# A change to a kernel

A Trainium2 kernel in raw Bass for eight cores. Each change is traced through the code before it is run; then its result is given, and at the end why.

## The inputs

From the reference program:

~~~python
kernel_name = 'mk_sandwich_d1_jaxref_1024_4cd6b0'
def setup_inputs(seed: int = 0):
    np.random.seed(seed)
    _w = jnp.asarray
    def _L0_attn_setup():
        import jax, jax.numpy as jnp
        import numpy as np
        B, N, QD = (4, 4096, 1024)
        HEADS, DIM_HEAD = (8, 64)
        HID = HEADS * DIM_HEAD
        SCALE = DIM_HEAD ** (-0.5)
        key = jax.random.key(seed)
        ks = jax.random.split(key, 6)
        s_in = 1.0 / np.sqrt(QD)
        s_h = 1.0 / np.sqrt(HID)
        return {'x': jax.random.normal(ks[0], (B, N, QD), dtype=jnp.float32), 'Wq': jax.random.uniform(ks[1], (QD, HID), jnp.float32, -s_in, s_in), 'Wk': jax.random.uniform(ks[2], (QD, HID), jnp.float32, -s_in, s_in), 'Wv': jax.random.uniform(ks[3], (QD, HID), jnp.float32, -s_in, s_in), 'Wo': jax.random.uniform(ks[4], (HID, QD), jnp.float32, -s_h, s_h), 'bo': jax.random.uniform(ks[5], (QD,), jnp.float32, -s_h, s_h)}
    _L0_attn_in = _L0_attn_setup()
    def _L0_ffn_setup():
        import jax, jax.numpy as jnp
        import numpy as np
        TOP_K = 2
        key = jax.random.key(seed)
        ks = jax.random.split(key, 8)
        B, S, D = (2, 2048, 1024)
        N_r, N_s = (16, 2)
        u = jax.random.normal(ks[0], (B, S, D), dtype=jnp.float32)
        centroids = jax.random.normal(ks[1], (N_r, D), dtype=jnp.float32)
        expert_biases = jnp.zeros((N_r,), dtype=jnp.float32)
        Wr = jax.random.normal(ks[2], (N_r, D, D), dtype=jnp.float32) * (1.0 / np.sqrt(D))
        br = jax.random.normal(ks[3], (N_r, D), dtype=jnp.float32) * 0.01
        Ws = jax.random.normal(ks[4], (N_s, D, D), dtype=jnp.float32) * (1.0 / np.sqrt(D))
        bs = jax.random.normal(ks[5], (N_s, D), dtype=jnp.float32) * 0.01
        return {'u': u, 'centroids': centroids, 'expert_biases': expert_biases, 'Wr': Wr, 'br': br, 'Ws': Ws, 'bs': bs}
    _L0_ffn_in = _L0_ffn_setup()
    _d = {
        "L0_attn_x": _L0_attn_in["x"],
        "L0_attn_Wq": _L0_attn_in["Wq"],
        "L0_attn_Wk": _L0_attn_in["Wk"],
        "L0_attn_Wv": _L0_attn_in["Wv"],
        "L0_attn_Wo": _L0_attn_in["Wo"],
        "L0_attn_bo": _L0_attn_in["bo"],
        "L0_ffn_centroids": _L0_ffn_in["centroids"],
        "L0_ffn_expert_biases": _L0_ffn_in["expert_biases"],
        "L0_ffn_Wr": _L0_ffn_in["Wr"],
        "L0_ffn_br": _L0_ffn_in["br"],
        "L0_ffn_Ws": _L0_ffn_in["Ws"],
        "L0_ffn_bs": _L0_ffn_in["bs"],
    }
    _x0 = _d["L0_attn_x"]
    _d["L0_attn_x"] = jax.random.normal(jax.random.fold_in(jax.random.key(seed), 1), (8, 4096, 1024), dtype=_x0.dtype)
    del _x0
    return _d
~~~

## The kernel

This version passes the check below. Parts that the changes do not touch are left out, as marked.

~~~python
from contextlib import contextmanager
import numpy as np
import ml_dtypes
import concourse.bass as bass
import concourse.mybir as mybir
from concourse.bass_utils import run_bass_kernel_spmd
F32 = mybir.dt.float32
BF16 = mybir.dt.bfloat16
U32 = mybir.dt.uint32
I32 = mybir.dt.int32
AF = mybir.ActivationFunctionType
ALU = mybir.AluOpType
AX = mybir.AxisListType
N_CORES = 8
NTOK = 4096
D = 1024
P = 128
NT = NTOK // P
# ... lines 19 to 23 left out
NE = 16
NSH = 2
EPS = 1e-5
CAP = NTOK // P
SURE = 2 * NTOK // P
NSLOT = 2 * NTOK // P + NE - 1
# ... lines 30 to 38 left out
class Queues:
    def __init__(self):
# ... lines 41 to 43 left out
        self.sem = {}
        self.seen = {}
# ... lines 46 to 48 left out
    def put(self, eng, key, fn, chan=None, n=1):
        chan, step = (chan, 16 * n) if chan else (eng, 1)
        self.count[chan] = self.count.get(chan, 0) + step
        assert key not in self.token, key
        self.token[key] = (chan, self.count[chan])
        self.lists[eng].append((fn, chan, step))
    def wait(self, e, *key):
        chan, value = self.token[key]
        mark = (self.now, chan)
        if self.seen.get(mark, 0) < value:
            self.seen[mark] = value
            e.wait_ge(self.sem[chan], value)
    def emit(self, eng, e):
        self.now = eng
        for fn, chan, step in self.lists[eng]:
# ... lines 64 to 66 left out
            if chan != eng:
                for one in done:
                    one.then_inc(self.sem[chan], 16)
            else:
                if done is not None:
                    done.then_inc(self.sem[chan], 1)
@contextmanager
def from_table(nc, e, prefix, tab, row, cols):
    first = nc.next_id()
    regs = [e.alloc_register(f"row{row}_{c}_{first}") for c, _ in cols]
    for reg, (c, _) in zip(regs, cols):
        e.reg_load(reg, tab[row:row + 1, c:c + 1])
    yield [(reg, e.snap(reg, donate=True).with_bounds(min_val=0, max_val=m)) for reg, (_, m) in zip(regs, cols)]
    for reg in regs:
        e.free_register(reg)
    for n in range(first, nc.next_id()):
        try:
            tmp = nc.lookup_reg(f"{prefix}_tmp_{n}")
        except ValueError:
            continue
        e.free_register(bass.RegisterHandle(name=tmp.name, engine=tmp.engine))
def build_nc():
    nc = bass.Bass("TRN2", target_bir_lowering=False)
# ... lines 90 to 110 left out
    yr = internal("yr", [NSLOT * P, D], F32)
    gtd = internal("gtd", [NE + NSH, NTOK], BF16)
    size = 212736
    base, _ = nc.bump_sbuf(size, "left", align_bytes=128)
    AT = nc.alloc_sbuf_tensor_at
    def at(name, shape, dt, off):
        return AT(name, shape, dt, offset=base + off)
    XH = 0
    WB = 131072
    V8 = WB + 3 * 16384
    CN = V8 + 8192
    xh = [at(f"xh{t}", [P, D], F32, XH + t * 4096) for t in range(NT)]
# ... lines 123 to 144 left out
    pos = const("pos", [P, 2 * NT], U32)
    gate = const("gate", [P, 2 * NT], F32)
    cA = const("cA", [P, NT], F32)
    nm2 = const("nm2", [P, NT], F32)
    rs2 = const("rs2", [P, NT], F32)
    nr2 = const("nr2", [P, NT], F32)
    eall = const("eall", [P, 2 * NT], F32)
    zidx = const("zidx", [P, NE + 1], U32)
    tabi = const("tabi", [P, 8], I32)
    bn = [const(f"bn{i}", [P, 12], F32) for i in range(2)]
    ag = [const(f"ag{i}", [P, 8], F32) for i in range(2)]
    lv = [const(f"lv{i}", [P, 4], F32) for i in range(2)]
    rs = [const(f"rs{i}", [P, 4], F32) for i in range(2)]
    nmk = [const(f"nmk{i}", [P, 4], F32) for i in range(2)]
    gmk = const("gmk", [P, 4], F32)
    dmk = const("dmk", [P, 4], F32)
    alk = const("alk", [P, 4], F32)
    sgk = [const(f"sgk{i}", [P, 4], F32) for i in range(2)]
    ssb = const("ssb", [P, 4], F32)
    nqm = [const(f"nqm{i}", [P, 8], F32) for i in range(2)]
    qsm = [const(f"qsm{i}", [P, 8], F32) for i in range(2)]
    rq = [const(f"rq{i}", [P, 8], F32) for i in range(2)]
    fb = [const(f"fb{i}", [P, 4], F32) for i in range(2)]
    sml = [const(f"sml{i}", [P, 16], F32) for i in range(2)]
    RO = cur[0]
    s4 = const("s4", [P, 64], F32)
    mx = const("mx", [P, 32], F32)
    mi = const("mi", [P, 32], U32)
    d4 = const("d4", [P, 68], F32)
    e4 = const("e4", [P, 68], F32)
    mf = const("mf", [P, 8], F32)
    oh = [const(f"oh{i}", [P, 64], F32) for i in range(2)]
    Mc = const("Mc", [P, 80], BF16)
    M4 = const("M4", [P, 64], BF16)
    rt1 = const("rt1", [P, 64], F32)
    rt2 = const("rt2", [P, 64], F32)
    Gb = const("Gb", [P, 64], BF16)
    assert cur[0] - RO >= 2 * D
    sm4 = const("sm4", [P, 4], F32)
    posf = const("posf", [P, 8], F32)
    TM = (cur[0] + 127) // 128 * 128
    assert TM + 17408 <= size, TM
    OV = RES * 4096
    xr = [at(f"xr{i}", [P, D], F32, OV + i * 4096) for i in range(4)]
    hT = [at(f"hT{i}", [P, 8 * 512], BF16, OV + 16384 + i * 8192) for i in range(2)]
    hb = [at(f"hb{i}", [P, D], BF16, OV + 32768 + i * 2048) for i in range(2)]
    ekT = [at(f"ekT{c}", [P, 512], BF16, OV + 36864 + c * 1024) for c in range(4)]
    ek = [at(f"ek{i}", [P, 1024], BF16, OV + 40960 + i * 2048) for i in range(2)]
    vb = [at(f"vb{i}", [P, 512], BF16, OV + 45056 + i * 1024) for i in range(4)]
    wqb = at("wqb", [P, 8 * HID], BF16, WB + 16384)
    wkb = at("wkb", [P, 8 * HID], BF16, WB + 24576)
    wob = at("wob", [P, 4 * D], BF16, WB + 24576)
    wvb = at("wvb", [P, 8 * HID], BF16, V8)
    Mb = at("Mb", [P, 4 * D], BF16, V8)
    qs = [at(f"qs{i}", [P, HID], F32, TM + i * 2048) for i in range(2)]
    qe = [at(f"qe{i}", [P, HID], F32, TM + 4096 + i * 2048) for i in range(2)]
    qn = [at(f"qn{i}", [P, HID], BF16, TM + 8192 + i * 1024) for i in range(2)]
    Esb = at("Esb", [P, 512], F32, TM + 10240)
    ctx = at("ctx", [P, 512], BF16, TM + 12288)
    ctxT = at("ctxT", [P, 512], BF16, TM + 13312)
    bo3 = at("bo3", [P, D], BF16, TM + 14336)
    bof = at("bof", [P, D], F32, WB + 32768)
    wsa = at("wsa", [P, D], F32, OV + 49152)
    wsb = at("wsb", [P, D], F32, OV + 53248)
    wsc = at("wsc", [P, D], BF16, OV + 57344)
    stg = [at(f"stg{i}", [P, QTR], BF16, OV + 59392 + i * 4096) for i in range(4)]
    qT = [at(f"qT{t}", [P, HID], BF16, WB + (t * 1024 if t < 16 else 32768 + (t - 16) * 1024))
          for t in range(NT)]
    ub = [at(f"ub{i}", [P, D], BF16, (WB + 16384 if i < 8 else TM + 4096 - 16384) + i * 2048) for i in range(NU)]
    uT = [at(f"uT{i}", [P, D], BF16, TM + i * 2048) for i in range(2)]
    gts = at("gts", [NE, 512], BF16, TM + 16384)
    ypos = at("ypos", [P, 2 * NT], U32, TM + 16384)
    yf = at("yf", [P, 2 * NT], F32, TM + 16640)
    zero = at("zero", [P, D], BF16, TM + 14336)
    wfull = at("wfull", [P, 3 * WSZ], BF16, WB)
    xs = [at(f"xs{i}", [P, D], BF16, V8 + i * 2048) for i in range(4)]
    xsT = [at(f"xsT{i}", [P, D], BF16, TM + i * 2048) for i in range(2)]
    ro = [at(f"ro{i}", [P, D], F32, TM + 4096 + i * 4096) for i in range(3)]
    rr = [at(f"rr{i}", [P, D], F32, WB + i * 4096) for i in range(5)]
    zo = [at(f"zo{i}", [P, D], F32, WB + 20480 + i * 4096) for i in range(2)]
# ... lines 225 to 231 stand in the diff
    pa = [PA(f"pa{i}", [P, 1024], F32) for i in range(2)]
    pm = [pa[0][:, 0:512], pa[0][:, 512:1024], pa[1][:, 0:512], pa[1][:, 512:1024]]
    pT = [PA(f"pT{i}", [P, 1024], BF16) for i in range(2)]
    pkf = PA("pkf", [P, 1024], F32)
    pK = [pkf[:, i * 512:(i + 1) * 512].bitcast(BF16) for i in range(2)]
    n16p = pkf[:, NB % 2 * 512 + 128:NB % 2 * 512 + 144]
    last_row = []
    Q = Queues()
    put, wait = Q.put, Q.wait
    class Ring:
        def __init__(self, n):
            self.n, self.users, self.rel = n, {}, []
        def take(self, key, release):
            k = len(self.rel)
            prev = self.rel[k - self.n] if k >= self.n else None
            self.rel.append(release)
            self.users[key] = (k % self.n, prev)
        def bank(self, key):
            return self.users[key][0]
        def free(self, e, key):
            prev = self.users[key][1]
            if prev is not None:
                wait(e, *prev)
    rT = Ring(2)
    rM = Ring(4)
    def setup():
        put("S", ("sq",), lambda e: [e.dma_start(out=sq[:], in_=sq_in[:])], "d_sq")
        for t in range(8):
            X(t)
        def v0(e):
            e.memset(epsc[:], EPS)
            e.memset(ones16[:], 1.0)
            e.memset(Mc[:], 0.0)
            return e.memset(ctx[:], 0.0)
        put("V", ("set",), v0)
        put("G", ("wk",), lambda e: (wait(e, "X", 0), [e.dma_start(out=wkb[:], in_=wk[:])])[-1], "d_wk")
        put("G", ("wv",), lambda e: (wait(e, "X", 3), [e.dma_start(out=wvb[:], in_=wv[:])])[-1], "d_wv")
        put("G", ("wq",), lambda e: (wait(e, "wk"), [e.dma_start(out=wqb[:], in_=wq[:])])[-1], "d_wq")
    def tables_in(g):
        if g == 1:
            put("S", ("bof",), lambda e: [e.dma_start(out=bof[:], in_=bo[:])], "d_bof")
            put("S", ("cst",), lambda e: [e.dma_start(out=cst[:], in_=cst_in[:])], "d_cst")
            put("S", ("ebr",), lambda e: [e.dma_start(out=ebr[:], in_=ebi[:])], "d_ebr")
            put("G", ("ct",), lambda e: [e.dma_start(out=ct[:], in_=cen[:])], "d_ct")
        if g == 2:
            B3()
            half_rows()
    def xt(t):
        return xh[t] if t < RES else xr[t % 4]
    def X(t):
        def f(e):
            if t >= RES + 4:
                wait(e, "H", t - 4)
            if t >= 8:
                wait(e, "X", t - 8)
            if t == 4:
                wait(e, "wk")
            return [e.dma_start(out=xt(t)[:], in_=xin[t * P:(t + 1) * P, :])]
        put("S", ("X", t), f, f"d_x{t % 8}")
    def ST(t):
        g, i = divmod(t, 4)
        def f(e):
            wait(e, "X", t)
            if g >= 2:
                wait(e, "RS", g - 2)
            b = bn[t % 2]
            e.bn_stats(b[:, 0:6], xt(t)[:, 0:512])
            e.bn_stats(b[:, 6:12], xt(t)[:, 512:1024])
            e.drain()
            return e.bn_aggr(ag[g % 2][:, 2 * i:2 * i + 2], b[:, 0:12])
        put("V", ("ST", t), f)
    def RS(g):
        def f(e):
            wait(e, "ST", 4 * g + 3)
            if g >= 2:
                wait(e, "H", 4 * g - 5)
            if g == 0:
                wait(e, "set")
            a = ag[g % 2][:].rearrange("p (i c) -> p i c", c=2)
            e.activation(lv[g % 2][:].rearrange("p (i c) -> p i c", c=1), a[:, :, 1:2], AF.Ln, bias=epsc[:])
# ... lines 312 to 314 left out
    def H(t):
        g, i = divmod(t, 4)
        def f(e):
            wait(e, "RS", g)
            if t >= 2:
                wait(e, "TH", t - 2)
# ... lines 321 to 323 left out
    def TH(t):
        key = ("TH", t)
        rT.take(key, ("EH", t))
        def f(e):
            wait(e, "H", t)
            if t == 0:
                wait(e, "sq")
            rT.free(e, key)
            b = pT[rT.bank(key)]
            for k in range(8):
                m = e.transpose(b[:, k * P:(k + 1) * P], hb[t % 2][:, k * P:(k + 1) * P], eye)
            return m
        put("P", key, f)
    def EH(t):
        g, i = divmod(t, 4)
        def f(e):
            wait(e, "TH", t)
            if g >= 2:
                wait(e, "Q", 4 * (g - 2) + 3)
            o = hT[g % 2][:].rearrange("p (k n) -> p k n", k=8)[:, :, i * P:(i + 1) * P]
            return e.copy(o, pT[rT.bank(("TH", t))][:].rearrange("p (k n) -> p k n", k=8))
        put("A", ("EH", t), f)
    def K(g, c):
        key = ("K", g, c)
        rM.take(key, ("KE", g, c))
        def f(e):
            wait(e, "EH", 4 * g + 3)
# ... lines 351 to 371 left out
    def KE(g, c):
        def f(e):
# ... lines 374 to 376 left out
            if g >= 2:
                wait(e, "EU", g - 2)
# ... lines 379 to 398 left out
    def V(t):
# ... lines 400 to 402 left out
        def f(e):
            wait(e, "EH", t)
# ... lines 405 to 419 left out
    def E(g):
        key = ("E", g)
        rM.take(key, ("EU", g))
# ... lines 423 to 433 left out
    def AL(g):
        put("V", ("DK", g), lambda e: (wait(e, "EU", g - 1), wait(e, "AL", g - 1) if g > 1 else 0, e.drain(),
                                       e.tensor_tensor(dmk[:], nmk[g % 2][:], nmk[(g - 1) % 2][:], ALU.subtract))[-1])
        def f(e):
            wait(e, "DK", g)
            wait(e, "EU", g - 1)
            return e.activation(alk[:], dmk[:], AF.Exp)
        put("A", ("AL", g), f)
    def EU(g):
        def f(e):
            wait(e, "E", g)
            b = pm[rM.bank(("E", g))]
            wait(e, "KE", g, 3)
            if g == 0:
                e.tensor_copy(ssb[:], sgk[0][:])
                return e.tensor_copy(Esb[:], b)
            wait(e, "AL", g)
            if g == NG - 1:
                for c in range(4):
                    for h in range(2):
                        r = slice(h * DH, (h + 1) * DH)
                        k = slice(c * P + h * DH, c * P + (h + 1) * DH)
                        e.scalar_tensor_tensor(ctx[r, k], Esb[r, k], alk[r, c:c + 1], b[r, k], ALU.mult, ALU.add)
                return e.tensor_tensor(ssb[:], ssb[:], alk[:], ALU.mult)
            e.tensor_tensor(ssb[:], ssb[:], alk[:], ALU.mult)
            for c in range(4):
                e.scalar_tensor_tensor(Esb[:, c * P:(c + 1) * P], Esb[:, c * P:(c + 1) * P], alk[:, c:c + 1],
                                       b[:, c * P:(c + 1) * P], ALU.mult, ALU.add)
            e.drain()
            return e.tensor_tensor(ssb[:], ssb[:], sgk[g % 2][:], ALU.add)
        put("V", ("EU", g), f)
    def QQ(t):
        g, i = divmod(t, 4)
        key = ("Q", t)
# ... lines 468 to 481 left out
    def QS(t):
        def f(e):
            wait(e, "Q", t)
            if t >= 2:
                wait(e, "QE", t - 2)
            b = pm[rM.bank(("Q", t))]
# ... lines 488 to 529 left out
    def WSL(k):
# ... lines 531 to 534 left out
        put("S", ("WSA", k), la, "d_wsa", 2)
# ... lines 536 to 542 left out
    def WSO(k):
# ... lines 544 to 546 left out
        put("S", ("WSO", k), st, "d_wso")
# ... lines 548 to 551 left out
        n, c = quarter(q)
        def f(e):
            if q >= 4:
                wait(e, "PS", q - 4)
            return [e.dma_start(out=stg[q % 4][:], in_=wr[n][:, c])]
        put("G", ("PL", q), f, f"d_pl{q % 4}")
    def PS(q):
        n, c = quarter(q)
        def f(e):
            wait(e, "PL", q)
            return [e.dma_start(out=wbf[n][:, c], in_=stg[q % 4][:])]
        put("S", ("PS", q), f, f"d_ps{q % 4}")
    def X4(g, i):
        if 4 * g + 8 + i < NT:
            X(4 * g + 8 + i)
    def first_pass():
        for t in range(4):
            ST(t)
        RS(0)
        for t in range(4):
            H(t)
            TH(t)
            EH(t)
        for g in range(NG):
            n = [4 * g + 4 + i for i in range(4)] if g + 1 < NG else []
            p = [4 * g - 4 + i for i in range(4)] if g else []
            t = [4 * g + i for i in range(4)]
            if g:
                WSO(g - 1)
            WSL(g)
            K(g, 0)
            if p:
                TQ(p[1])
                QR(p[3])
                QN(p[3])
            if n:
                ST(n[0])
            KM(g, 0)
            if p:
                EQ(p[1])
            KE(g, 0)
            tables_in(g)
            PL(3 * g)
            K(g, 1)
            if p:
                TQ(p[2])
            if n:
                ST(n[1])
            KM(g, 1)
            if p:
                EQ(p[2])
            KE(g, 1)
            K(g, 2)
            if p:
                TQ(p[3])
            if n:
                ST(n[2])
            KM(g, 2)
            if p:
                EQ(p[3])
            KE(g, 2)
            K(g, 3)
            TK(g, 0)
            if n:
                ST(n[3])
                RS(g + 1)
            KM(g, 3)
            KE(g, 3)
            WSD(g)
            PL(3 * g + 1)
            V(t[0])
            TK(g, 1)
            if g:
                AL(g)
            if n:
                H(n[0])
            X4(g, 0)
            EV(t[0])
            PS(3 * g)
            V(t[1])
# ... lines 632 to 648 stand in the diff
            EV(t[2])
            EK(g, 0)
            EK(g, 1)
# ... lines 652 to 673 stand in the diff
            QS(t[1])
            QR(t[0])
# ... lines 676 to 686 stand in the diff
                TC()
            QE(t[2])
            PS(3 * g + 2)
            QQ(t[3])
            if n:
                TQ(t[0])
            QS(t[3])
            QR(t[2])
            QN(t[2])
            if n:
                EQ(t[0])
            QE(t[3])
        WSO(NG - 1)
        t = NT - 1
        TQ(t - 2)
        EQ(t - 2)
        QR(t)
        QN(t)
        middle()
        TQ(t - 1)
        EQ(t - 1)
        W(0)
        TQ(t)
        EQ(t)
    def WO():
        def wo_f(e):
            wait(e, "K", NG - 1, 3)
            return [e.dma_start(out=wob[:], in_=wo[:])]
        put("G", ("wo",), wo_f, "d_wo")
    def TC():
        key = ("TC",)
        rT.take(key, ("EC",))
        def tc(e):
            wait(e, "EU", NG - 1)
            rT.free(e, key)
            for c in range(4):
                m = e.transpose(pT[rT.bank(key)][:, c * P:(c + 1) * P], ctx[:, c * P:(c + 1) * P], eye)
            return m
        put("P", key, tc)
        put("V", ("EC",), lambda e: (wait(e, "TC"), e.tensor_copy(ctxT[:], pT[rT.bank(key)][:, 0:512]))[-1])
        def div(e):
            e.tensor_tensor(ssb[:], ssb[:], sgk[(NG - 1) % 2][:], ALU.add)
            e.drain()
            e.reciprocal(ssb[:], ssb[:])
            e.drain()
            return e.tensor_scalar(ssb[:], ssb[:], SCALE, None, ALU.mult)
        put("V", ("DIV",), div)
    def middle():
        for c in range(4):
            for o in range(2):
                mk = ("MM", c, o)
                rM.take(mk, ("ME", c, o))
                def mm(e, c=c, o=o, mk=mk):
                    wait(e, "EC")
                    wait(e, "wo")
                    rM.free(e, mk)
                    return e.matmul(pm[rM.bank(mk)], ctxT[:, c * P:(c + 1) * P],
                                    wob[:, c * D + o * 512:c * D + (o + 1) * 512], start=True, stop=True)
                put("P", mk, mm)
                def me(e, c=c, o=o, mk=mk):
                    wait(e, *mk)
                    wait(e, "V", NT - 1)
                    dst = Mb[:, c * D + o * 512:c * D + (o + 1) * 512]
                    wait(e, "DIV")
                    if o:
                        return e.tensor_scalar(dst, pm[rM.bank(mk)], ssb[:, c:c + 1], None, ALU.mult)
                    return e.activation(dst, pm[rM.bank(mk)], AF.Copy, scale=ssb[:, c:c + 1])
                put("V" if o else "A", ("ME", c, o), me)
    def B3():
        def b3(e):
            wait(e, "bof")
            e.tensor_copy(bo3[:], bof[:])
            e.drain()
            e.tensor_tensor(bof[:], bof[:], bo3[:], ALU.subtract)
            e.drain()
            e.tensor_copy(bo3[32:64, :], bof[32:64, :])
            e.tensor_copy(bo3[64:96, :], bof[64:96, :])
            e.drain()
            e.tensor_tensor(bof[64:96, :], bof[64:96, :], bo3[64:96, :], ALU.subtract)
            e.drain()
            return e.tensor_copy(bo3[64:96, :], bof[64:96, :])
        put("V", ("B3",), b3)
    def X2(t):
        def f(e):
            wait(e, "Q", NT - 1)
# ... lines 772 to 776 left out
            return [e.dma_start(out=xh[t][:], in_=xin[t * P:(t + 1) * P, :])]
        put("S", ("X2", t), f, f"d_xx{t}")
# ... lines 779 to 815 left out
    def Y(t):
        def f(e):
# ... lines 818 to 821 left out
            e.scalar_tensor_tensor(xh[t][:], pa[t % 2][:], rs[t % 2][:, 0:1], xh[t][:], ALU.mult, ALU.add,
# ... lines 823 to 828 left out
    def SQ(t):
        def f(e):
# ... lines 831 to 834 left out
            e.activation(un(t)[:], xh[t][:], AF.Square, bias=nm2[:, t:t + 1], accum_out=sml[t % 2][:, 1:2])
# ... lines 836 to 844 left out
    def U(t):
        def f(e):
            wait(e, "SQ", t)
            if t % 2:
                return e.tensor_scalar(un(t)[:], xh[t][:], nm2[:, t:t + 1], rs2[:, t:t + 1], ALU.add, ALU.mult)
            e.drain()
            return e.activation(un(t)[:], xh[t][:], AF.Identity, bias=nr2[:, t:t + 1], scale=rs2[:, t:t + 1])
# ... lines 852 to 869 left out
    batch_of = [b for b, (_, w) in enumerate(BATCHES) for _ in range(w)]
# ... lines 871 to 929 left out
        before = BATCHES[b - 1][1] if b else 4
# ... lines 931 to 994 left out
    def EG(b):
# ... lines 996 to 1005 left out
        put("S", ("GD", b), g, "d_gd")
# ... lines 1007 to 1023 left out
    def SCAT(b, part=None):
        t0, w = BATCHES[b]
        def f(e):
# ... lines 1027 to 1034 left out
            return [e.indirect_dma_start(
                out=xd[:], out_offset=bass.IndirectOffsetOnAxis(ap=pos[:, col(t, k):col(t, k) + 1], axis=0),
# ... lines 1037 to 1106 left out
    def tables():
# ... lines 1108 to 1171 left out
        def tb(e):
# ... lines 1173 to 1241 left out
            return e.tensor_copy(tabi[:, 0:7], tf[:, 0:7])
        put("V", ("TB",), tb)
    def ZF(n):
        def f(e):
# ... lines 1246 to 1251 left out
            return [e.indirect_dma_start(
                out=xd[:], out_offset=bass.IndirectOffsetOnAxis(ap=zidx[:, n:n + 1], axis=0),
# ... lines 1254 to 1286 left out
    def fetch(e, b, src, part):
        for h in part:
            e.dma_start(out=wfull[:, b * WSZ + h * QTR:b * WSZ + (h + 1) * QTR],
                        in_=src[:, h * QTR:(h + 1) * QTR]).then_inc(Q.sem[f"d_w{b}"], 16)
    def by_buffer(e, buf, one):
        with e.If_eq(buf, 0):
            one(0)
        with e.Else():
            with e.If_eq(buf, 1):
                one(1)
            with e.Else():
                one(2)
    def WL(j, h):
        def f(e):
            wait(e, "TB")
            wait(e, "MM2", j - 1)
            with from_table(nc, e, "Pool", tabi, j, ((2, NE - 1), (3, 2))) as ((reg, val), (buf, _)):
                with e.If_ne(reg, 0):
                    src = wr[bass.ds(val, 1), :, :].rearrange("a p c -> (a p) c")
                    by_buffer(e, buf, lambda b: fetch(e, b, src, (2 * h, 2 * h + 1)))
        Q.own("G", f)
    def WH(j):
        def f(e):
# ... lines 1310 to 1315 left out
            with from_table(nc, e, "Pool", tabi, j, ((4, NE), (3, 2))) as ((reg, val), (buf, _)):
                with e.If_ne(reg, 0):
                    src = wbf[bass.ds(val, 1), :, :].rearrange("a p c -> (a p) c")
                    by_buffer(e, buf, lambda b: fetch(e, b, src, range(4)))
        Q.own("G", f)
    xb = xd.rearrange("(b p) d -> b p d", p=P)
    def unless_last(e, buf, sem, dma):
        with e.If_ne(buf, 3):
            dma().then_inc(sem, 16)
        with e.Else():
            e.nop().then_inc(sem, 16)
    def XL(j):
        def f(e):
# ... lines 1329 to 1340 left out
            cols = ((5, NE * CAP - 1), (0, 3)) if j >= SURE else ((5, NE * CAP - 1),)
            with from_table(nc, e, "SP", tabi, j, cols) as regs:
                def dma():
                    rows = xb[bass.ds(regs[0][1], 1), :, :].rearrange("a p d -> (a p) d")
                    return e.dma_start(out=xs[j % 4][:], in_=rows)
                if j < SURE:
                    dma().then_inc(Q.sem[f"d_xl{j % 4}"], 16)
                else:
                    unless_last(e, regs[1][0], Q.sem[f"d_xl{j % 4}"], dma)
                return []
        put("S", ("XL", j), f, f"d_xl{j % 4}")
    def TX2(j):
        key = ("TX2", j)
        rT.take(key, ("EX", j))
        def f(e):
            wait(e, "XL", j)
            rT.free(e, key)
            for k in range(8):
                m = e.transpose(pT[rT.bank(key)][:, k * P:(k + 1) * P], xs[j % 4][:, k * P:(k + 1) * P], eye)
            return m
        put("P", key, f)
    def EX(j):
        def f(e):
            wait(e, "TX2", j)
            if j == 0:
                wait(e, "SC", NT - 1)
            if j == 1:
                wait(e, "TB")
            if j >= 2:
                wait(e, "MM2", j - 2)
            if j >= SURE:
                wait(e, "EX", j - 2)
            b = pT[rT.bank(("TX2", j))]
            if j % 2:
                return e.tensor_copy(xsT[1][:], b[:])
            return e.copy(xsT[0][:], b[:])
        put("V" if j % 2 else "A", ("EX", j), f)
    def MM2(j):
        def f(e, o):
            wait(e, "EX", j)
            if j == 0:
                wait(e, "Y", NT - 1)
            if j >= 2:
                wait(e, "EO", j - 2, o)
        def arrival(e, b, first):
            loads = ([(NE, 2)], [(v + 1, v // 2) for v in range(2, 15, 2)],
                     [(v + 1, v // 2 + 1) for v in range(1, 14, 2)])[b]
            with e.If_ne(first, 0):
                for code, m in loads:
                    if code == NE or code <= j + 1:
                        with e.If_eq(first, code):
                            e.wait_ge(Q.sem[f"d_w{b}"], 64 * m)
        def both(e, b, first):
            if j:
                arrival(e, b, first)
            for o in range(2):
                for k in range(8):
                    c = b * WSZ + k * D + o * 512
                    m = e.matmul(pa[j % 2][:, o * 512:(o + 1) * 512], xsT[j % 2][:, k * P:(k + 1) * P],
                                 wfull[:, c:c + 512], start=(k == 0), stop=(k == 7))
                m.then_inc(Q.sem["P"], 1)
        def f0(e):
            f(e, 0)
            f(e, 1)
            if j == 0:
                wait(e, "LD0", 0)
                both(e, 0, None)
                return
            if j == 1:
                wait(e, "TB")
            with from_table(nc, e, "PE", tabi, j, ((0, 3), (1, NE))) as ((buf, _), (first, _)):
                with e.If_eq(buf, 0):
                    both(e, 0, first)
                with e.Else():
                    with e.If_eq(buf, 1):
                        both(e, 1, first)
                    with e.Else():
                        both(e, 2, first)
        Q.count["P"] = Q.count.get("P", 0) + 1
        Q.token[("MM1", j)] = ("P", Q.count["P"])
        put("P", ("MM2", j), f0)
    def EO(j, o):
        def f(e):
            wait(e, "MM1" if o == 0 else "MM2", j)
            if j < 3:
                wait(e, "SCAT", NB - 2)
                wait(e, "SCAT", NB - 1)
                if j == 2:
                    for n in range(8, NE + 1):
# ... lines 1430 to 1435 stand in the diff
            return e.tensor_copy(ro[j % 3][:, s], pa[j % 2][:, s])
        put("A" if o == 0 else "V", ("EO", j, o), f)
    yb = yr.rearrange("(b p) d -> b p d", p=P)
    def YS(j):
        def f(e):
            if j == 0:
# ... lines 1442 to 1451 stand in the diff
        def f(e):
            if not passed:
                seen = dict(Q.seen)
            else:
                seen = passed[0][2]
            reg = e.alloc_register(f"pass{j}")
            e.reg_load(reg, tabi[j:j + 1, 0:1])
            for o in range(2):
                wait(e, "EO", j - 2, o)
            branch = e.If_ne(reg, 3)
            branch.__enter__()
            passed.append((j, branch, seen, reg))
        Q.own("P", f)
    def PASSED():
        def f(e):
            total = Q.token[("MM2", NSLOT - 1)][1]
            while passed:
                j, branch, seen, reg = passed.pop()
                branch.__exit__(None, None, None)
                with e.Else():
                    e.matmul(pa[j % 2][:, 0:P], eye, eye, start=True, stop=True).then_inc(
                        Q.sem["P"], total - skipped_from[j])
                e.free_register(reg)
            Q.seen.clear()
            Q.seen.update(seen)
        Q.own("P", f)
    skipped_from = {}
    def experts():
        ZF(0)
        LD0(2)
        ZF(NE)
        for n in range(1, 8):
            ZF(n)
        for j in range(4):
            XL(j)
        TX2(0)
        EX(0)
        for j in range(NSLOT):
            if j >= SURE:
                skipped_from[j] = Q.count["P"]
                PASS(j)
            if j + 4 < NSLOT:
                XL(j + 4)
            if j == 0:
                MM2(0)
            if j + 1 < NSLOT:
                TX2(j + 1)
                EX(j + 1)
            if j:
                MM2(j)
            EO(j, 0)
            EO(j, 1)
            YS(j)
            if j == 1:
                RW(NB - 1)
                TG(NB - 1)
                EG(NB - 1)
            if 5 <= j < 9:
                YP(j - 5)
            if j == 9:
                BR()
            if j + 1 < NSLOT:
                WL(j + 1, 0)
                WH(j + 1)
            if j == 0:
                for n in range(8, NE):
                    ZF(n)
            if j >= 1:
                WL(j, 1)
        PASSED()
    def BR():
        def brx_f(e):
            wait(e, "YP", 3)
            return [e.dma_start(out=brx[0:NE, :], in_=brr[:])]
        put("G", ("BRX",), brx_f, "d_brx")
        put("G", ("BSX",), lambda e: [e.dma_start(out=brx[NE:NE + NSH, :], in_=bss[:])], "d_bsx")
    def slots_done(e):
        wait(e, "MM2", NSLOT - 1)
    def GT(c):
        def f(e):
            if c == 0:
                wait(e, "GD", NB - 1)
                wait(e, "HD")
                slots_done(e)
            if c >= 2:
                wait(e, "SH", 8 * (c - 1) - 1)
            return [e.dma_start(out=gtx[c % 2][:], in_=gtd[:, c * (NTOK // 4):(c + 1) * (NTOK // 4)])]
# ... lines 1539 to 1551 stand in the diff
                return e.activation(ub2[t % 4][:], xh[t][:], AF.Identity, bias=nr2[:, t:t + 1], scale=rs2[:, t:t + 1])
            return e.tensor_scalar(ub2[t % 4][:], xh[t][:], nm2[:, t:t + 1], rs2[:, t:t + 1], ALU.add, ALU.mult)
        put("V" if t % 2 else "A", ("UR", t), f)
    def TS(t):
        key = ("TS", t)
        rT.take(key, ("ES", t))
        def f(e):
            wait(e, "UR", t)
            rT.free(e, key)
            for k in range(8):
                m = e.transpose(pT[rT.bank(key)][:, k * P:(k + 1) * P], ub2[t % 4][:, k * P:(k + 1) * P], eye)
            return m
        put("P", key, f)
    def ES(t):
        def f(e):
            wait(e, "TS", t)
            if t == 0:
                slots_done(e)
            if t >= 2:
                wait(e, "SH", t - 2)
            return e.activation(uT2[t % 2][:], pT[rT.bank(("TS", t))][:], AF.Copy, scale=0.5)
        put("A", ("ES", t), f)
    def SH(t):
        def f(e):
            wait(e, "ES", t)
            if t == 0:
                e.wait_ge(Q.sem["d_w2"], 64 * 8)
                wait(e, "BRX")
                wait(e, "BSX")
                wait(e, "EO", NSLOT - 1, 0)
                wait(e, "EO", NSLOT - 1, 1)
            if t >= 2:
                wait(e, "C1", t - 2)
            if t % 8 == 0:
                wait(e, "GTX", t // 8)
            for o in range(2):
                b = pa[t % 2][:, o * 512:(o + 1) * 512]
                e.matmul(b, gtx[t // 8 % 2][:, t % 8 * P:(t % 8 + 1) * P], brx[:, o * 512:(o + 1) * 512],
                         start=True, stop=False)
                e.matmul(b, eye, ub2[t % 4][:, o * 512:(o + 1) * 512], start=False, stop=False)
                for k in range(8):
                    m = e.matmul(b, uT2[t % 2][:, k * P:(k + 1) * P],
                                 wfull[:, 2 * WSZ + k * D + o * 512:2 * WSZ + k * D + (o + 1) * 512],
                                 start=False, stop=(k == 7))
            return m
        put("P", ("SH", t), f)
    def RG(t, k):
        n = 2 * t + k
        def f(e):
            if n == 0:
                slots_done(e)
                for j in range(NSLOT - 3, NSLOT):
                    wait(e, "YS", j)
            if n >= 5:
                wait(e, "C2" if (n - 5) % 2 else "C1", (n - 5) // 2)
            c = col(t, k)
            return [e.indirect_dma_start(
                out=rr[n % 5][:], out_offset=None, in_=yr[:],
                in_offset=bass.IndirectOffsetOnAxis(ap=ypos[:, c:c + 1], axis=0),
                bounds_check=last_row[1], oob_is_err=False)]
        put("G", ("RG", t, k), f, f"d_rg{n % 5}")
    def CC(t):
        a = acc[t % 3]
        def f(e):
            wait(e, "SH", t)
            wait(e, "RG", t, 0)
            if t >= 3:
                wait(e, "O", t - 3)
            return e.scalar_tensor_tensor(a[:], rr[2 * t % 5][:], gate[:, col(t, 0):col(t, 0) + 1], pa[t % 2][:],
                                          ALU.mult, ALU.add)
        put("V", ("C1", t), f)
        def g(e):
            wait(e, "RG", t, 1)
            wait(e, "C1", t)
            if t >= 2:
                wait(e, "RF", t - 2)
            e.scalar_tensor_tensor(a[:], rr[(2 * t + 1) % 5][:], gate[:, col(t, 1):col(t, 1) + 1],
                                   a[:], ALU.mult, ALU.add, accum_out=sml[t % 2][:, 0:1])
            e.drain()
            return e.tensor_scalar(sml[t % 2][:, 1:2], sml[t % 2][:, 0:1], -1.0 / D, None, ALU.mult)
# ... lines 1632 to 1652 left out
    def Z(t):
        def f(e):
# ... lines 1655 to 1657 left out
            return e.activation(zo[t % 2][:], xh[t][:], AF.Identity, bias=fb[t % 2][:, 0:1])
        put("A", ("Z", t), f)
    def O(t):
# ... lines 1661 to 1668 left out
        put("S", ("OUT", t), h, f"d_o{t % 2}")
    def last_pass():
# ... lines 1671 to 1710 left out
        put("S", ("END",), end)
    def half_rows():
        hv = at("hv", [NSH, 512], BF16, TM + 16384)
# ... lines 1714 to 1720 left out
        put("S", ("HD",), g, "d_hd", 8)
# ... lines 1722 to 1727 left out
    for b in range(3):
        Q.count.setdefault(f"d_w{b}", 0)
    for name in Q.count:
        Q.sem[name] = nc.alloc_semaphore("s_" + name)
    with nc.Block() as block:
        @block.sync
        def _(e):
            Q.emit("S", e)
        @block.gpsimd
        def _(e):
            for name, n in (("list", NE * NTOK), ("slot", NSLOT * P)):
                last_row.append(e.alloc_register("last_" + name))
                e.reg_mov(last_row[-1], n - 1)
            Q.emit("G", e)
        @block.tensor
        def _(e):
            Q.emit("P", e)
        @block.vector
        def _(e):
            Q.emit("V", e)
        @block.scalar
        def _(e):
            Q.emit("A", e)
# ... lines 1751 to 1764 left out
def kernel(L0_attn_x, L0_attn_Wq, L0_attn_Wk, L0_attn_Wv, L0_attn_Wo,
# ... lines 1766 to 1793 left out
    in_maps = [dict(com, xin=np.ascontiguousarray(x[b])) for b in range(N_CORES)]
    res = run_bass_kernel_spmd(nc, in_maps, core_ids=list(range(N_CORES)))
    return np.stack([r["out"] for r in res.results], axis=0)
~~~

## The check

Each version is built for the chip and then run in the instruction-level simulator with its race detector on. The run must end, and the outputs must be finite and agree with the reference within bounds. A version can fail by a data race, a semaphore race, a deadlock, NaN or inf, wrong values, a read of memory that it has not written, or a refusal by the build. The simulator fills memory that was never written with NaN and refuses most reads of bytes that still belong to an earlier tile. The race detector takes semaphore waits and drains, with what follows from them, as order. Queue order serves between TensorE's matmuls and transposes, except in the row-tile case below; on another engine it does not order a compute instruction's write after an earlier compute instruction's read, whatever the distance. It also counts as data races, when nothing orders them, two engines on one PSUM bank and 32-partition quadrant, reads included; two matmuls from different row tiles of one tiling mode into one bank and quadrant; and two Pool instructions in which different Q7 cores both read or both write the same 16 partitions, the cores being counted from each operand's start partition. A wait on an engine's compute instruction covers its earlier compute instructions. Most reads of SBUF or PSUM bytes last written under another tensor's name are refused, padding included.

## Change 1, to the kernel above

~~~diff
--- before.py
+++ after.py
@@ -225,7 +225,7 @@
     uT2 = [at(f"uT2_{i}", [P, D], BF16, WB + 28672 + i * 2048) for i in range(2)]
     gtx = [at(f"gtx{i}", [NE + NSH, NTOK // 4], BF16, V8 + i * 2048) for i in range(2)]
     acc = [at(f"acc{i}", [P, D], F32, TM + i * 4096) for i in range(3)]
-    ub2 = [at(f"ub2_{i}", [P, D], BF16, (TM + 12288 if i < 2 else V8) + i * 2048) for i in range(4)]
+    ub2 = [at(f"ub2_{i}", [P, D], BF16, (V8 + 4096 if i < 2 else TM + 8192) + i * 2048) for i in range(4)]
     brx = at("brx", [NE + NSH, D], BF16, RO)
     assert TM + 17408 <= size, (TM, size)
     PA = nc.alloc_psum_tensor
@@ -632,17 +632,14 @@
             TK(g, 2)
             if n:
                 H(n[1])
-                TH(n[0])
             X4(g, 1)
-            if n:
-                EH(n[0])
             EV(t[1])
             V(t[2])
             TK(g, 3)
             if n:
-                TH(n[1])
+                TH(n[0])
                 H(n[2])
-                EH(n[1])
+                EH(n[0])
             X4(g, 2)
             if g == NG - 1:
                 WO()
@@ -652,22 +649,24 @@
             PL(3 * g + 2)
             V(t[3])
             if n:
-                TH(n[2])
+                TH(n[1])
                 H(n[3])
-                EH(n[2])
+                EH(n[1])
             X4(g, 3)
             EV(t[3])
             PS(3 * g + 1)
             QQ(t[0])
             if n:
-                TH(n[3])
-                EH(n[3])
+                TH(n[2])
+                EH(n[2])
             else:
                 E(g)
             QS(t[0])
             QE(t[0])
             QQ(t[1])
             if n:
+                TH(n[3])
+                EH(n[3])
                 E(g)
             else:
                 EU(g)
@@ -676,11 +675,11 @@
             QN(t[0])
             QE(t[1])
             QQ(t[2])
-            if n:
-                EU(g)
             QS(t[2])
             QR(t[1])
             QN(t[1])
+            if n:
+                EU(g)
             if not n:
                 TQ(t[0])
                 EQ(t[0])
@@ -1430,6 +1429,8 @@
                         wait(e, "ZF", n)
             else:
                 wait(e, "YS", j - 3)
+            if j >= SURE:
+                wait(e, "EO", j - 3, o)
             s = slice(o * 512, (o + 1) * 512)
             if o == 0:
                 return e.copy(ro[j % 3][:, s], pa[j % 2][:, s])
@@ -1442,10 +1443,23 @@
                 wait(e, "EO", 0, 0)
                 wait(e, "EO", 0, 1)
                 return [e.dma_start(out=yr[0:P, :], in_=ro[0][:])]
-            with from_table(nc, e, "SP", tabi, j, ((6, NSLOT - 1),)) as ((_, place),):
-                wait(e, "EO", j, 0)
-                wait(e, "EO", j, 1)
-                return [e.dma_start(out=yb[bass.ds(place, 1), :, :].rearrange("a p d -> (a p) d"), in_=ro[j % 3][:])]
+            cols = ((6, NSLOT - 1), (0, 3)) if j >= SURE else ((6, NSLOT - 1),)
+            with from_table(nc, e, "SP", tabi, j, cols) as regs:
+                def rows():
+                    wait(e, "EO", j, 0)
+                    wait(e, "EO", j, 1)
+                    return e.dma_start(out=yb[bass.ds(regs[0][1], 1), :, :].rearrange("a p d -> (a p) d"),
+                                       in_=ro[j % 3][:])
+                if j < SURE:
+                    return [rows()]
+                seen = dict(Q.seen)
+                with e.If_ne(regs[1][0], 3):
+                    rows().then_inc(Q.sem[f"d_ys{j % 3}"], 16)
+                with e.Else():
+                    e.dma_start(out=yr[j * P:(j + 1) * P, :], in_=xh[j - SURE][:]).then_inc(Q.sem[f"d_ys{j % 3}"], 16)
+                Q.seen.clear()
+                Q.seen.update(seen)
+            return []
         put("S", ("YS", j), f, f"d_ys{j % 3}")
     passed = []
     def PASS(j):
@@ -1539,13 +1553,12 @@
         put("S", ("GTX", c), f, f"d_gtx{c % 2}")
     def UR(t):
         def f(e):
-            if t < 2:
-                wait(e, "YS", NSLOT - 1)
-                wait(e, "YS", NSLOT - 2)
-                wait(e, "YS", NSLOT - 3)
             if t >= 4:
                 wait(e, "SH", t - 4)
             elif t >= 2:
+                for j in range(NSLOT - 3, NSLOT):
+                    wait(e, "YS", j)
+            else:
                 slots_done(e)
             if t % 2 == 0:
                 wait(e, "NR")
~~~

### Trace

1. Hunk by hunk.
- Hunk 1 moves `ub2`: 0 and 1 go to V8+4096 and V8+6144, 2 and 3 to TM+12288 and TM+14336.
- Hunks 2 to 4 shift TH/EH of group g+1 later on P and A, and `EU(g)` after `QN(t[1])` on V.
- Hunk 5 adds `wait(e, "EO", j - 3, o)` to EO for j >= SURE.
- Hunk 6 makes YS(j), j >= SURE, conditional: a real store with EO waits, or a store of `xh[j - SURE]` into `yr[j*P:(j+1)*P]`. Both raise `d_ys{j%3}` by 16.
- Hunk 7 swaps the UR waits: t<2 gets `slots_done`, t=2,3 get the last three YS.

2. `ub2` bytes. gtx0 and gtx1 are 1024 bf16 each, so V8..V8+4096. ub2_0 and ub2_1 fill V8+4096..V8+8192, ending at CN. ub2_2 and ub2_3 fill TM+12288..TM+16384, which is `ro[2]`, past acc2's end at TM+12288. Nothing live overlaps.

3. Does UR(0) or UR(1) hit xs[2] or xs[3] in use? They wait on MM2(78), and every TX2 that reads xs precedes it on P, or precedes the Else matmul that raises the same total. XL data is awaited by TX2. That closes on `slots_done`.

4. First-pass shift. Could H wait on a TH behind it? H(n[2]) waits on TH(n[0]), put on P just before; H(n[3]) waits on TH(n[1]), likewise put before. TH(n[2]) needs the pT slot of TH(n[0]), released by EH(n[0]), put two stages earlier. TH(n[3]) needs EH(n[1]), also earlier. K(g+1,0) waits on EH(4g+7), put in the trip before. No cycle appears.

5. `EU(g)` later on V. In the ring of four, the takes run V(t3), Q0, Q1, E, Q2, Q3 if V takes one, as its hidden lines suggest. Q2 then needs a slot released before Q0, not E's, so QS(t2) ahead of EU does not block. On the last trip the EU call sits where it was. No deadlock is visible here.

6. YS source operand. `xh[0..14]` is [128,1024] F32 into 128 rows of F32 `yr`: shapes agree, and j=78 gives xh[14]. Who orders Y's writes of xh before this DMA? YS(j) for j<64 waits on EO(j,1) on V, which lies after Y on V, so S has that order. The target block j is free only if no used slot's column 6 names it; the lines of `tables` are left out, so this stays open.

7. EO in skipped slots. YS(j-3) in its Else arm no longer implies EO(j-3), so EO(j) would overwrite EO(j-3)'s half of `ro` with no completion wait. The added `wait(e, "EO", j - 3, o)` closes that pair.

8. UR(2) on A overwrites the half of ro[2] that EO(77,0) wrote on A; UR(3) on V does so for EO(77,1). Skipped YS(77) carries no EO wait. UR(0), then TS(0), then ES(0) would carry the order to A if ES(0) stands before UR(2); the body of `last_pass` is left out. Open.

9. Seen-state in YS. `seen = dict(Q.seen)` is taken before the If and restored after Else, so a wait emitted in only one arm is not counted later. `return []` leaves the emit loop with nothing more to increment, as XL already does. Each arm adds 16, so counts match.

10. Can two YS increments on one `d_ys` semaphore be in flight at once? Before the change, YS(j) waited on EO(j,0), and EO(j) waits on YS(j-3): so S issued YS(75) only after YS(72) had landed. That chain is what made the shared semaphore sound. In the Else arm those EO waits are gone.

11. By hand. NSLOT = 64+15 = 79 and SURE = 64. Sixteen experts share 8192 assignments, so rounding up to blocks of 128 adds about half a block each: roughly 72 slots in use and 72 to 78 skipped. On d_ys0, YS(0), YS(3), ... reach 16·25 = 400 at YS(72), 416 at YS(75), 432 at YS(78).

12. S queue near the end: the last XL is XL(78), put at j=74, before YS(74). After it come YS(74), YS(75), YS(76), YS(77), YS(78). In the Else arms they hold register loads, a branch and a `dma_start`, with no wait at all. The printed YS body has no wait on YS(j-3).

13. Does a wait depend on the intermediate value? EO(75,0) on A and EO(75,1) on V execute `wait(e, "YS", j - 3)`, that is d_ys0 >= 400. YS(75), and even YS(78), can be issued while YS(72) still runs. Increments of YS(75) can then bring the semaphore to 400 before YS(72) completes. EO(76) has the same trouble with 73 and 76 on d_ys1, EO(77) with 74 and 77 on d_ys2.

14. Does the queue order close it? The Trainium skill's DMA page states that completion is not FIFO per issuing engine, and that two in-flight DMAs sharing a semaphore let the later one fill the earlier one's count. So same-queue issue from SP gives no order between these increments. The kernel heeds this elsewhere: X(t) has `if t >= 8: wait(e, "X", t - 8)` on `d_x{t % 8}`.

15. Could XL's hidden waits rescue it? They might order YS(72) against YS(69), but no XL stands between YS(75) and YS(72) that could learn of YS(72): XL(77) and XL(78) would have to wait on YS(72) itself, which xs reuse gives no cause for. YS(78) after YS(75) has nothing between but other YS. EO(78) waits on YS(75) at 416, which YS(78) can help meet. This remains even if only 75 to 78 are skipped.

16. Weighing. The semaphore race of steps 12 to 15 holds on every schedule with at least four skipped slots, which the routing makes very likely. It is met during the experts' tail, before the last pass where step 8's possible write conflict lies. Step 6's row clash is unproved. The stores themselves are harmless to the result, so values would likely be right. The forecast is a refusal by the race detector for a wait on `d_ys` that different increments can meet.

Verdict before the run: it fails with a semaphore race (chance of passing: 14 in 100).

### Result

The version failed with a semaphore race.

~~~text
SemaphoreRace: SP (I-2112) increments semaphore 170:s_d_ys0 from 400 to 416 and is not ordered after DVE (I-33965)'s wait for it >= 400, which can be met by SP (I-2032) (incremented it to 400) and also by this update: on hardware the wait may pass after either.
~~~

## Trying a fix

Steps 10 to 15 found it: DVE (I-33965) is EO(75,1) waiting for YS(72), 16·25 = 400; SP's I-2032 is YS(72), and I-2112 is YS(75), adding 400 to 416 from an arm without EO waits. SP must await YS(j-3) before either arm. Step 8's EO(77) order gets explicit waits.

~~~diff
--- before.py
+++ after.py
@@ -1453,4 +1453,5 @@
                 if j < SURE:
                     return [rows()]
+                wait(e, "YS", j - 3)
                 seen = dict(Q.seen)
                 with e.If_ne(regs[1][0], 3):
@@ -1559,4 +1560,5 @@
                 for j in range(NSLOT - 3, NSLOT):
                     wait(e, "YS", j)
+                wait(e, "EO", NSLOT - 2, t - 2)
             else:
                 slots_done(e)
~~~

Each YS(j) from 64 on now adds to its semaphore only after YS(j-3) landed, so it is ordered after every increment that EO's wait counts. The counts stay equal, and SP waits only for earlier stores, so no cycle arises. UR(2) and UR(3) wait for the EO writes they overwrite. The open risk is step 6: column 6 may name a block that a skipped slot's store also writes. The left-out part of tables likely keeps them apart. Chance of passing: 80 in 100.

The patched version passed the check.

The run confirms that `wait(e, "YS", j - 3)` on SP, ahead of both arms, cures the semaphore race; the patched version was not run on a chip. The change's conditional store stays, but a skipped slot's store now waits for the one three slots back, an overlap given up. The `EO` wait in `UR` was not tested alone. It is a precaution that rests on the left-out body of `last_pass` and may add order that was not needed.

## Why change 1 failed

An increment that a wait does not count is safe when it is ordered after that wait, or after the increments that the wait counted. `YS(75)`'s `Else` arm had neither order against `EO(75,1)`'s wait for 400. SP's queue does not give one either: by the Trainium skill's DMA page, completion is not FIFO per issuing engine.

Before change 1, the unconditional `EO` waits in `YS` gave that order.

The result on a chip could be wrong: if `YS(72)` is a real store still reading `ro[0]`, `EO(75)` can overwrite rows that it has not yet read (not run).

The trace in hindsight. The forecast before change 1 was run was right. Steps 10 to 14 decided it: the lost `EO` wait, the two counts, and no order from SP's queue. Step 11's "roughly 72 slots in use" is an estimate, and the message does not give the number. Steps 5, 6, 8 and 15 rested partly on left-out lines. The patched version keeps the moved `ub2`, the `xh` stores and the first-pass shift, so step 6's doubt is settled for the simulator only. Step 8's doubt is not settled for change 1 alone, because the patch added a wait there. No second fault showed. The one wait added in `YS` covers all three `d_ys` semaphores.

To carry over. When one arm of a branch issues a DMA without the waits that the unconditional version had, check whether those waits ordered its increment against a wait for an earlier DMA's count on the same semaphore. If nothing else gives that order, put the increment after that wait or after the increments that the wait counts, or use a separate semaphore.
